# A change to a kernel

A Trainium2 kernel in raw Bass. Each change is traced through the code before it is run; then its result is given, and at the end why.

## The inputs

From the reference program:

~~~python
kernel_name = 'mk_decoder_preln_d2_seqx_r4_8e0d24'
~~~

The reference program's inputs, by name, type and shape:

~~~text
x: float32 [16, 256, 256]
ctx_1024: float32 [16, 256, 256]
L0_attn_ln1_w: float32 [256]
L0_attn_mu_r: float32 [256]
L0_attn_mu_k: float32 [256]
L0_attn_mu_v: float32 [256]
L0_attn_mu_w: float32 [256]
L0_attn_mu_g: float32 [256]
L0_attn_Wr: float32 [256, 256]
L0_attn_Wk: float32 [256, 256]
L0_attn_Wv: float32 [256, 256]
L0_attn_Wg: float32 [256, 256]
L0_attn_Wo: float32 [256, 256]
L0_attn_w0: float32 [256]
L0_attn_wA: float32 [256, 64]
L0_attn_wB: float32 [64, 256]
L0_attn_u: float32 [16, 16]
L0_attn_gn_w: float32 [16, 16]
L0_attn_gn_b: float32 [16, 16]
L0_attn_ln2_w: float32 [256]
L0_attn_ffn_w1: float32 [256, 1024]
L0_attn_ffn_w2: float32 [1024, 256]
L0_xattn_ln_gamma: float32 [256]
L0_xattn_ln_beta: float32 [256]
L0_xattn_w_q: float32 [256, 1024]
L0_xattn_w_kv: float32 [256, 2048]
L0_xattn_w_out: float32 [1024, 256]
L0_xattn_b_out: float32 [256]
L0_xattn_gate: float32 [1]
L0_ffn_clip_x: float32 [1]
L0_ffn_clip_down: float32 [1]
L0_ffn_w_gate: float32 [704, 256]
L0_ffn_w_up: float32 [704, 256]
L0_ffn_w_down: float32 [256, 704]
L1_attn_A_log: float32 [16]
L1_attn_B: float32 [16, 256]
L1_attn_C: float32 [256, 16]
L1_attn_D: float32 [256]
L1_attn_W_delta: float32 [256, 256]
L1_attn_b_delta: float32 [256]
L1_xattn_W: float32 [256, 256]
L1_xattn_b: float32 [256]
L1_ffn_weight_q: int8 [256, 256]
L1_ffn_weight_scale: float32 [256]
L1_ffn_bias: float32 [256]
~~~

## The kernel

This version passes the check below. Parts that the changes do not touch are left out, as marked.

~~~python
from contextlib import ExitStack
import concourse.bass as bass
from concourse import mybir
F32 = mybir.dt.float32
BF16 = mybir.dt.bfloat16
ALU = mybir.AluOpType
ACT = mybir.ActivationFunctionType
AX = mybir.AxisListType.X
P = 128
ROUND = 12582912.0
EPS_LN = 1e-5
EPS_RMS = 1e-6
# ... lines 13 to 18 left out
    def __init__(self, sem, per=1):
        self.sem, self.per = sem, per
    def at(self, b, n=None):
        return self.sem, b * self.per + (self.per if n is None else n)
class Ring:
    def __init__(self, banks, full, free, uses):
        self.banks, self.full, self.free = banks, full, free
        n = len(banks)
        self.place = {use: (i % n, i // n) for i, use in enumerate(uses)}
        self.count = [len(range(k, len(uses), n)) for k in range(n)]
    def tile(self, use):
        return self.banks[self.place[use][0]]
    def full_sem(self, use):
        return self.full[self.place[use][0]]
    def free_sem(self, use):
        return self.free[self.place[use][0]]
    def filled(self, use, b):
        k, i = self.place[use]
        return self.full[k], b * self.count[k] + i + 1
    def emptied(self, use, b):
        k, i = self.place[use]
        return self.free[k], b * self.count[k] + i + 1
    def first(self, use, b):
        return self.place[use][1] == 0 and not later(b)
    def clear(self, use, b):
        k, i = self.place[use]
        return self.free[k], b * self.count[k] + i
class Chain:
    def __init__(self, eng, sem):
        self.eng, self.sem, self.total, self.base, self.n = eng, sem, 0, 0, 0
# ... lines 49 to 66 left out
    def link(self, ins):
        self.mark(ins)
        self.wait()
class Core:
# ... lines 71 to 74 left out
    def bank(self, name, dt=F32):
        return self.ctx.enter_context(self.nc.psum_tensor(f"{self.tag}_{name}", [P, 512], dt))
    def sem(self, name):
        return self.ctx.enter_context(self.nc.semaphore(f"{self.tag}_{name}"))
    def flag(self, name, per=1):
        return Flag(self.sem(name), per)
    def ring(self, name, n, uses):
        return Ring([self.bank(f"{name}{k}") for k in range(n)],
                    [self.sem(f"{name}{k}_full") for k in range(n)],
                    [self.sem(f"{name}{k}_free") for k in range(n)], uses)
# ... lines 85 to 88 left out
def make_identity(pool, ident, zeroed, made):
    pool.memset(ident[:], 0.0).then_inc(zeroed, 1)
    pool.wait_ge(zeroed, 1)
    pool.affine_select(out=ident[:], in_=ident[:], compare_op=ALU.not_equal, fill=1.0, base=0,
                       pattern=[[-1, P]], channel_multiplier=1).then_inc(made, 1)
def pass_a(nc, w, x_d, ctx_d, x2_d, y2_d, v_d, amax_col):
    B, T, D = x_d.shape
    H = w["L0_attn_u"].shape[0]
    DK = D // H
    LORA = w["L0_attn_wA"].shape[1]
    FF = w["L0_attn_ffn_w1"].shape[1]
    INNER = w["L0_xattn_w_q"].shape[1]
    DH = 64
    XH = INNER // DH
    C = D // P
    TT = T // P
    HP = P // DK
    FC = FF // P
    IC = INNER // P
    HG = 4
    with ExitStack() as ctx:
        m = Core(nc, ctx, "a")
        sb, sem, flag = m.sb, m.sem, m.flag
        wr, wk, wv, wg, wo = (sb(n, [P, C, D]) for n in ("wr", "wk", "wv", "wg", "wo"))
        wA = sb("wA", [P, C, LORA])
        wB = sb("wB", [LORA, D])
        w1 = sb("w1", [P, C, FF])
        w2 = sb("w2", [P, FC, D])
        wq = sb("wq", [P, C, INNER])
        wkv = sb("wkv", [P, C, 2 * INNER])
        wout = sb("wout", [P, IC, D])
        vec_rows = sb("vec_rows", [11 * C, P])
# ... lines 121 to 126 left out
        ident = sb("ident", [P, P])
        head_of = sb("head_of", [P, HP])
        u_head = sb("u_head", [P, C, HP, DK])
        center = sb("center", [P, P])
        spread = sb("spread", [P, DK, P])
# ... lines 132 to 145 left out
        state = [sb(f"state{f}", [P, DK, T]) for f in range(C)]
        rS = sb("rS", [P, DK, T])
        mix = {n: rS[:, 2 * k:2 * k + 2, :] for k, n in enumerate("rkvwg")}
        o, og = (sb(n, [P, TT * H, DK]) for n in ("o", "og"))
        osq = og
        osum, ovar, orstd = (sb(n, [P, TT * H]) for n in ("osum", "ovar", "orstd"))
        xq = sb("xq", [P, TT, D])
        oT, z, hz, hzT = (sb(n, [P, TT, D]) for n in ("oT", "z", "hz", "hzT"))
        qst = sb("qst", [P, TT, 6])
        qmv = sb("qmv", [P, TT, 2])
        qvar, qrstd = sb("qvar", [P, TT]), sb("qrstd", [P, TT])
        gT = sb("gT", [P, FC, T])
        cx, cxT = sb("cx", [P, TT, D]), sb("cxT", [P, C, T])
        xqT, xkT = sb("xqT", [P, IC, T]), sb("xkT", [P, IC, T])
        xv = sb("xv", [P, TT, INNER])
# ... lines 161 to 167 stand in the diff
        wait_pad = sb("wait_pad", [P, 1])
        R = m.ring("R", 2, ["hT", "lo", "v", "k", "w", "r", "g", "c"])
# ... lines 170 to 177 stand in the diff
        zeroed, ones_set, const_made = sem("zeroed"), sem("ones_set"), sem("const_made")
        folded = sem("folded")
        tanh_gate = sem("tanh_gate")
# ... lines 181 to 187 stand in the diff
        out_done = flag("out_done", 32)
        var_f, rstd_f, h_done = flag("var_f"), flag("rstd_f"), flag("h_done")
        dx_done, mix_done = flag("dx_done"), flag("mix_done", 5)
        d_done, rk_done = flag("d_done"), flag("rk_done")
        kv_done = flag("kv_done", C)
        scan_done = flag("scan_done", C)
        rS_done = flag("rS_done", C)
        rS_used = flag("rS_used", C - 1)
        osq_done, ovar_done, orstd_done, og_done, gate_done = (
# ... lines 197 to 203 stand in the diff
                 (wo, "L0_attn_Wo", C), (wA, "L0_attn_wA", C), (w1, "L0_attn_ffn_w1", C), (w2, "L0_attn_ffn_w2", FC),
                 (wq, "L0_xattn_w_q", C), (wkv, "L0_xattn_w_kv", C), (wout, "L0_xattn_w_out", IC)]
        vectors = [("ln1_w", "L0_attn_ln1_w"), ("mu_r", "L0_attn_mu_r"), ("mu_k", "L0_attn_mu_k"),
                   ("mu_v", "L0_attn_mu_v"), ("mu_w", "L0_attn_mu_w"), ("mu_g", "L0_attn_mu_g"), ("w0", "L0_attn_w0"),
                   ("ln2_w", "L0_attn_ln2_w"), ("gamma", "L0_xattn_ln_gamma"), ("beta", "L0_xattn_ln_beta")]
        N_LOADS = 16 * (len(loads) + 1 + len(vectors) + 1 + 4)
        def col(name, f):
            return cols[:, COL[name], f:f + 1]
        block = ctx.enter_context(nc.Block())
        @block.sync
        def _(sp):
# ... lines 215 to 238 left out
            def spread_v(b):
# ... lines 240 to 242 left out
                for f in range(C):
# ... lines 244 to 246 left out
                    src = src.unsqueeze(1).to_broadcast([HP, DK, DK * T])
                    sp.dma_start(state[f][:].rearrange("p j t -> p (j t)"), src).then_inc(vb_in[f].sem, 16)
            def store(a):
                sp.wait_ge(*y2_done.at(a))
                sp.dma_start(rows_of(x2_d, a), x2[:]).then_inc(out_done.sem, 16)
# ... lines 252 to 270 left out
        def _(pool):
            steps = Chain(pool, pool_step)
            make_identity(pool, ident, zeroed, const_made)
            pool.memset(head_of[:], 1.0).then_inc(ones_set, 1)
            pool.wait_ge(ones_set, 1)
            steps.link(pool.affine_select(out=head_of[:], in_=head_of[:], compare_op=ALU.is_ge, fill=0.0, base=0,
                                          pattern=[[-DK, HP]], channel_multiplier=1))
            pool.affine_select(out=head_of[:], in_=head_of[:], compare_op=ALU.is_ge, fill=0.0, base=DK - 1,
                               pattern=[[DK, HP]], channel_multiplier=-1).then_inc(const_made, 1)
# ... lines 280 to 291 left out
            def keys(b, f):
                pool.wait_ge(*R.emptied("k", b))
                pool.wait_ge(*vb_in[f].at(b))
                pool.tensor_tensor(state[f][:], state[f][:], kT[:, f, :].unsqueeze(1).to_broadcast([P, DK, T]),
# ... lines 296 to 306 left out
            def rest(a, b):
# ... lines 308 to 316 left out
                pool.tensor_tensor(z[:], xq[:], bout[:].unsqueeze(1).to_broadcast([P, TT, D]),
# ... lines 318 to 344 left out
        def _(act):
# ... lines 346 to 352 left out
            def evacuate(ring, use, b, dst, scale=1.0):
                act.wait_ge(*ring.filled(use, b))
                act.activation(dst, ring.tile(use)[:], ACT.Copy, scale=scale).then_inc(ring.free_sem(use), 1)
# ... lines 356 to 358 left out
            def turned_front(b):
# ... lines 360 to 366 left out
                ins.then_inc(R.free_sem("hT"), 1)
            def front_rest(b):
                act.wait_ge(*R.filled("lo", b))
                ins = act.activation(lo[:], R.tile("lo")[0:LORA, 0:T], ACT.Tanh)
                ins.then_inc(R.free_sem("lo"), 1)
# ... lines 372 to 374 left out
                evacuate(R, "v", b, vT[:])
# ... lines 376 to 378 left out
                evacuate(R, "k", b, kT[:])
# ... lines 380 to 382 left out
                for f in range(C):
                    ins = act.activation(dT[:, f, :], R.tile("w")[:, f * T:(f + 1) * T], ACT.Exp, bias=col("w0", f))
                    if f == C - 1:
                        ins.then_inc(R.free_sem("w"), 1)
# ... lines 387 to 390 left out
                evacuate(R, "r", b, rT[:])
# ... lines 392 to 395 left out
                act.activation(sg[:], R.tile("g")[:], ACT.Tanh, scale=0.5).then_inc(R.free_sem("g"), 1)
            def outputs_out(b):
                if later(b):
                    act.wait_ge(*O.filled("oR", b - 1))
                evacuate(O, "o", b, ocT[:])
            def rows_out(b):
                if later(b):
                    act.wait_ge(*og_done.at(b - 1))
                evacuate(O, "oR", b, o[:])
            def context(a):
                evacuate(A, "cxT", a, cxT[:])
                for n in range(4):
                    evacuate(A, f"k{n}", a, xkT[:, 2 * n:2 * n + 2, :])
            def values(a):
                for n in range(4):
                    evacuate(A, f"v{n}", a, xv[:, n // 2, (n % 2) * 512:(n % 2) * 512 + 512])
            def ffn(a):
# ... lines 413 to 416 left out
                ins.then_inc(A.free_sem("hzT"), 1)
                for n in range(4):
                    act.wait_ge(*A.filled(f"f{n}", a))
                    ins = act.activation(gT[:, 2 * n:2 * n + 2, :], A.tile(f"f{n}")[:], ACT.Gelu)
                    ins.then_inc(A.free_sem(f"f{n}"), 1)
            def queries(a):
# ... lines 423 to 426 left out
                ins.then_inc(A.free_sem("xnT"), 1)
                for n in range(4):
                    evacuate(A, f"q{n}", a, xqT[:, 2 * n:2 * n + 2, :], scale=DH ** -0.5)
            def softmax(a, n):
                act.wait_ge(*nmax_done.at(a, n + 1))
                for t in range(TT):
                    ins = act.activation(ex[n % 2][:, t, :], S.tile(f"s{n}")[:, t * T:(t + 1) * T], ACT.Exp,
                                         bias=nmax[:, n, t:t + 1], accum_out=esum[:, n, t:t + 1])
                ins.then_inc(ex_done.sem, 1)
            def turned(a, n):
                act.wait_ge(*A.filled(f"exT{n}", a))
# ... lines 438 to 454 stand in the diff
            def iteration(b):
                turned_front(b)
                context(b - 1)
                front_rest(b)
                rest(b - 1, b)
            def rest(a, b):
                evacuate(A, "oT", a, oT[:])
                values(a)
                ffn(a)
# ... lines 464 to 471 left out
        def _(dve):
# ... lines 473 to 509 left out
            def own_token(b):
# ... lines 511 to 514 left out
                dve.tensor_tensor(cvT[:], R.tile("c")[:].rearrange("p (c t) -> p c t", c=C), vT[:], ALU.mult
                                  ).then_inc(R.free_sem("c"), 1)
# ... lines 517 to 519 left out
            def scans(b, f, js):
                dve.wait_ge(*d_done.at(b))
                dve.wait_ge(*kv_done.at(b, f + 1))
                for j in js:
                    ins = dve.tensor_tensor_scan(state[f][:, j, :], dT[:, f, :], state[f][:, j, :], 0.0,
                                                 ALU.mult, ALU.add)
                if js[-1] == DK - 1:
                    ins.then_inc(scan_done.sem, 1)
                    dve.wait_ge(*scan_done.at(b, f + 1))
            def read_state(b, f, part=0, parts=1):
                dve.wait_ge(*R.emptied("r", b))
                if f >= 1:
                    dve.wait_ge(*rS_used.at(b, f))
                js = slice(part * DK // parts, (part + 1) * DK // parts)
                n = DK // parts
                ins = dve.tensor_tensor(rS[:, js, 1:T], state[f][:, js, 0:T - 1],
                                        rT[:, f, 1:T].unsqueeze(1).to_broadcast([P, n, T - 1]), ALU.mult)
                if part == parts - 1:
                    ins.then_inc(rS_done.sem, 1)
            def group_norm(b):
                dve.wait_ge(*osq_done.at(b))
                link(dve.tensor_reduce(osum[:], osq[:], AX, ALU.add))
                dve.tensor_scalar(ovar[:], osum[:], 1.0 / DK, EPS_GN, ALU.mult, ALU.add).then_inc(ovar_done.sem, 1)
                dve.wait_ge(*orstd_done.at(b))
                link(dve.tensor_tensor(o[:], o[:], orstd[:].unsqueeze(2).to_broadcast([P, TT * H, DK]), ALU.mult))
                o3 = o[:].rearrange("p (t h) j -> p t (h j)", t=TT)
                link(dve.tensor_tensor(o3, o3, gnw[:].unsqueeze(1).to_broadcast([P, TT, D]), ALU.mult))
                link(dve.tensor_tensor(o3, o3, gnb[:].unsqueeze(1).to_broadcast([P, TT, D]), ALU.add))
# ... lines 548 to 558 left out
            def ffn(a):
                dve.wait_ge(*A.filled("z", a))
                ins = dve.tensor_tensor(z[:], z[:], A.tile("z")[:].rearrange("p (t d) -> p t d", t=TT), ALU.add)
                ins.then_inc(A.free_sem("z"), 1)
# ... lines 563 to 571 left out
            def cross_norm(a):
                dve.wait_ge(*A.filled("y", a))
                dve.wait_ge(*xb_done.at(a))
                ins = dve.tensor_tensor(xq[:], xq[:], A.tile("y")[:].rearrange("p (t d) -> p t d", t=TT), ALU.add)
                ins.then_inc(A.free_sem("y"), 1)
                dve.wait_ge(*A.emptied("y", a))
                stats(xq, qst, qmv)
                dve.tensor_scalar(qvar[:], qmv[:, :, 1], 1.0 + EPS_LN, EPS_LN * EPS_LN, ALU.mult, ALU.add
                                  ).then_inc(var_q.sem, 1)
                dve.wait_ge(*rstd_q.at(a, 3))
                normalise(hz, xq, qmv, qrstd).then_inc(xn_done.sem, 1)
            def head_max(a, n):
# ... lines 584 to 598 stand in the diff
                if later(a):
                    dve.wait_ge(*out_done.at(a - 1))
                ins = dve.tensor_tensor(x2[:], A.tile("x2")[:].rearrange("p (t d) -> p t d", t=TT), z[:], ALU.add)
                ins.then_inc(A.free_sem("x2"), 1)
                dve.wait_ge(*A.emptied("x2", a))
                stats(x2, qst, qmv)
                dve.tensor_scalar(qvar[:], qmv[:, :, 1], EPS_LN, None, ALU.add).then_inc(var_q.sem, 1)
                dve.wait_ge(*rstd_q.at(a, 4))
                ins = normalise(y2, x2, qmv, qrstd)
# ... lines 608 to 617 left out
            heads_wide = head_of[:].unsqueeze(2).to_broadcast([P, HP, DK])
            for f in range(C):
                dve.tensor_scalar(u_head[:, f, :, :], heads_wide, col("u", f), None, ALU.mult).then_inc(folded, 1)
            dve.scalar_tensor_tensor(center[:].rearrange("p (h j) -> p h j", h=HP), heads_wide, -1.0 / DK,
                                     ident[:].rearrange("p (h j) -> p h j", h=HP), ALU.mult, ALU.add
                                     ).then_inc(folded, 1)
            for j in range(DK):
                ins = dve.tensor_scalar(spread[:, j, :].rearrange("p (h j) -> p h j", h=HP), heads_wide, -1.0 / DK,
                                        None, ALU.mult)
            link(ins)
            for j in range(DK):
                ins = dve.tensor_scalar(spread[:, j, :].rearrange("p (h j) -> p h j", h=HP)[:, :, j], head_of[:],
                                        1.0 - 1.0 / DK, None, ALU.mult)
# ... lines 631 to 633 left out
            dve.tensor_scalar(wout[:], wout[:], tgate[:], None, ALU.mult).then_inc(folded, 1)
            dve.tensor_scalar(bout[:], bout[:], tgate[:], None, ALU.mult).then_inc(folded, 1)
            front(0)
            mixes(0)
            gate_(0)
            own_token(0)
            clear_first(0)
            for f in range(C):
                scans(0, f, range(DK))
                read_state(0, f)
# ... lines 644 to 663 stand in the diff
                if b is not None:
                    gate_(b)
                    own_token(b)
                    clear_first(b)
                ffn(a)
                if b is not None:
                    scans(b, 0, range(DK))
                    read_state(b, 0)
                cross_norm(a)
# ... lines 673 to 685 left out
        def _(pe):
            def claim(ring, use, b):
                if not ring.first(use, b):
                    pe.wait_ge(*ring.clear(use, b))
            def turn(ring, use, b, src):
                claim(ring, use, b)
                for f in range(C):
                    for t in range(TT):
                        ins = pe.transpose(ring.tile(use)[:, f * T + t * P:f * T + (t + 1) * P],
                                           src[:, t, f * P:(f + 1) * P], ident[:])
                ins.then_inc(ring.full_sem(use), 1)
            def to_cols(ring, use, b, weight, act_cols, halves=C, first=0):
                claim(ring, use, b)
                for k in range(halves):
                    for kc in range(C):
                        ins = pe.matmul(ring.tile(use)[:, k * T:(k + 1) * T],
                                        lhsT=weight[:, kc, (first + k) * P:(first + k + 1) * P],
                                        rhs=act_cols[:, kc, :], start=kc == 0, stop=kc == C - 1)
                ins.then_inc(ring.full_sem(use), 1)
            def to_rows(ring, use, b, act_cols, weight, chunks):
                claim(ring, use, b)
                for t in range(TT):
                    for kc in range(chunks):
                        ins = pe.matmul(ring.tile(use)[:, t * D:(t + 1) * D], lhsT=act_cols[:, kc, t * P:(t + 1) * P],
                                        rhs=weight[:, kc, :], start=kc == 0, stop=kc == chunks - 1)
                ins.then_inc(ring.full_sem(use), 1)
# ... lines 712 to 714 left out
            def front(b):
                pe.wait_ge(*mix_done.at(b, 1))
                claim(R, "lo", b)
                for kc in range(C):
                    ins = pe.matmul(R.tile("lo")[0:LORA, 0:T], lhsT=wA[:, kc, :], rhs=mix["w"][:, kc, :],
                                    start=kc == 0, stop=kc == C - 1)
                ins.then_inc(R.full_sem("lo"), 1)
# ... lines 722 to 726 left out
                claim(R, "w", b)
# ... lines 728 to 730 left out
                ins.then_inc(R.full_sem("w"), 1)
# ... lines 732 to 734 left out
                to_rows(R, "g", b, mix["g"], wg, C)
                pe.wait_ge(*rk_done.at(b))
                claim(R, "c", b)
# ... lines 738 to 741 left out
                ins.then_inc(R.full_sem("c"), 1)
            def outputs(b, f):
                pe.wait_ge(*rS_done.at(b, f + 1))
                if f == 0:
                    claim(O, "o", b)
# ... lines 747 to 749 left out
                for j in range(DK):
                    ins = pe.matmul(dst, lhsT=spread[:, j, :], rhs=rS[:, j, :], start=False, stop=j == DK - 1)
                ins.then_inc(O.full_sem("o") if f == C - 1 else rS_used.sem, 1)
            def turn_outputs(b):
                pe.wait_ge(*O.emptied("o", b))
                for t in range(TT):
                    for f in range(C):
                        ins = pe.transpose(O.tile("oR")[:, t * D + f * P:t * D + (f + 1) * P],
                                           ocT[:, f, t * P:(t + 1) * P], ident[:])
                ins.then_inc(O.full_sem("oR"), 1)
# ... lines 760 to 765 left out
            def values(a, parts):
                for n in parts:
                    claim(A, f"v{n}", a)
                    t, half = divmod(n, 2)
                    for kc in range(C):
                        ins = pe.matmul(A.tile(f"v{n}")[:], lhsT=cxT[:, kc, t * P:(t + 1) * P],
                                        rhs=wkv[:, kc, INNER + half * 512:INNER + (half + 1) * 512],
                                        start=kc == 0, stop=kc == C - 1)
                    ins.then_inc(A.full_sem(f"v{n}"), 1)
            def out_projection(a):
                pe.wait_ge(*A.emptied("oT", a))
                to_rows(A, "z", a, oT, wo, C)
# ... lines 778 to 780 left out
            def ffn(a):
# ... lines 782 to 788 left out
                to_rows(A, "y", a, gT, w2, FC)
# ... lines 790 to 795 left out
            def scores(a, n):
# ... lines 797 to 799 left out
                    pe.wait_ge(*A.emptied("k2", a))
                    pe.wait_ge(*A.emptied("k3", a))
                if n >= 2:
                    pe.wait_ge(*ex_done.at(a, n - 1))
                elif later(a):
                    pe.wait_ge(*ex_done.at(a - 1, XH - 1 + n))
                k, at = n // 2, (n % 2) * DH
                for t in range(TT):
                    ins = pe.matmul(S.tile(f"s{n}")[:, t * T:(t + 1) * T], lhsT=xqT[at:at + DH, k, t * P:(t + 1) * P],
# ... lines 809 to 855 stand in the diff
            pe.wait_ge(folded, N_FOLDED)
            turn_front(0)
            front(0)
            outputs(0, 0)
            outputs(0, 1)
            turn_outputs(0)
            def rest(a, b):
                turn_gated(a)
                values(a, (0,))
# ... lines 865 to 881 left out
def pass_bc(nc, w, ctx_d, x2_d, y2_d, y2_max, out_d):
    B, T, D = ctx_d.shape
    IM = w["L0_ffn_w_gate"].shape[0]
    NS = w["L1_attn_A_log"].shape[0]
    C = D // P
    TT = T // P
    IC = -(-IM // P)
    IL = IM - (IC - 1) * P
    PAIRS = B // 2
    TP = 2 * T
    rows_in = [P] * (IC - 1) + [IL]
    with ExitStack() as ctx:
        m = Core(nc, ctx, "c")
        sb = m.sb
        hid = sb("hid", [P, IC, B * T])
        hid_max = sb("hid_max", [P, 1])
        wgT, wuT = sb("wgT", [P, C, IM], BF16), sb("wuT", [P, C, IM], BF16)
        wdT = sb("wdT", [P, IC, D], BF16)
        gs, us, ds = sb("gs", [P, IC]), sb("us", [P, IC]), sb("ds", [P, C])
# ... lines 901 to 906 left out
        ident, identb = sb("ident", [P, P]), sb("identb", [P, P], BF16)
# ... lines 908 to 910 left out
        with ExitStack() as ctx2:
            m2 = Core(nc, ctx2, "w")
            sb2 = m2.sb
            wg_r, wu_r = sb2("wg_r", [P, IC, D]), sb2("wu_r", [P, IC, D])
# ... lines 915 to 921 left out
            wg_q, wu_q = sb2("wg_q", [P, IC, D], BF16), sb2("wu_q", [P, IC, D], BF16)
            wd_q = sb2("wd_q", [P, C, IM], BF16)
            ginv, uinv, dinv = sb2("ginv", [P, IC]), sb2("uinv", [P, IC]), sb2("dinv", [P, C])
# ... lines 925 to 931 left out
            W = m2.ring("W", 4, [f"g{i}" for i in range(IC)] + [f"u{i}" for i in range(IC)]
                        + [f"d{i}" for i in range(IC)] + ["wq", "delta", "wx", "b", "c", "vec", "dsrow"])
# ... lines 934 to 936 left out
            def _(sp):
                for r, name in ((wg_r, "L0_ffn_w_gate"), (wu_r, "L0_ffn_w_up")):
                    full = (IC - 1) * P
                    sp.dma_start(r[:, 0:IC - 1, :], w[name][0:full, :].rearrange("(c p) n -> p c n", p=P)
                                 ).then_inc(loaded, 16)
                    sp.dma_start(r[0:IL, IC - 1, :], w[name][full:IM, :]).then_inc(loaded, 16)
# ... lines 943 to 953 left out
            def _(pool):
                make_identity(pool, ident, zeroed, made)
# ... lines 956 to 961 left out
            def _(act):
# ... lines 963 to 965 left out
                def evacuate(use, dst, src):
                    act.wait_ge(*W.filled(use, 0))
                    act.activation(dst, src, ACT.Copy).then_inc(W.free_sem(use), 1)
                for name, dst in (("g", wgT), ("u", wuT)):
                    for i, n in enumerate(rows_in):
                        t = W.tile(f"{name}{i}")[:].bitcast(BF16)[:, 0:C * P].rearrange("p (c n) -> p c n", c=C)
                        evacuate(f"{name}{i}", dst[:, :, i * P:i * P + n], t[:, :, 0:n])
                for i, n in enumerate(rows_in):
                    evacuate(f"d{i}", wdT[0:n, i, :], W.tile(f"d{i}")[:].bitcast(BF16)[0:n, 0:D])
                evacuate("wq", wqT[:].rearrange("p c n -> p (c n)"), W.tile("wq")[:].bitcast(BF16)[:, 0:C * D])
                evacuate("delta", wdeltaT[:].rearrange("p c n -> p (c n)"), W.tile("delta")[:])
                evacuate("wx", wxT[:].rearrange("p c n -> p (c n)"), W.tile("wx")[:])
                evacuate("b", bT[:].rearrange("p c n -> p (c n)"), W.tile("b")[:, 0:C * NS])
                evacuate("c", cT[:], W.tile("c")[0:NS, 0:D])
                evacuate("vec", cols[:], W.tile("vec")[:, 0:2 * C])
                evacuate("dsrow", dsrow[:], W.tile("dsrow")[:, 0:D])
            @block.vector
            def _(dve):
                steps = Chain(dve, step)
                link = steps.link
                for r in (wg_r, wu_r):
                    dve.memset(r[IL:P, IC - 1, :], 1.0).then_inc(cleared, 1)
                dve.memset(hid[IL:P, IC - 1, :], 0.0)
                dve.memset(hid_max[:], 0.0)
                dve.wait_ge(made, 1)
                dve.tensor_copy(identb[:], ident[:]).then_inc(bf_ident, 1)
# ... lines 992 to 995 left out
                for r, q, s, i in ((wg_r, wg_q, gs, ginv), (wu_r, wu_q, us, uinv), (wd_r, wd_q, ds, dinv)):
# ... lines 997 to 999 left out
                    link(dve.reciprocal(i[:], s[:]))
# ... lines 1001 to 1005 left out
                for f in range(C):
                    ins = dve.tensor_scalar(dsdiag[:, f, :], ident[:], ds[:, f:f + 1], None, ALU.mult)
# ... lines 1008 to 1012 left out
                link(dve.reciprocal(sig[:], sig[:]))
# ... lines 1014 to 1016 left out
                link(dve.reciprocal(inv[:, 0:1], scale[:, 0:1]))
# ... lines 1018 to 1020 left out
            def _(pe):
                def claim(use):
                    if not W.first(use, 0):
                        pe.wait_ge(*W.clear(use, 0))
                pe.wait_ge(bf_ident, 1)
                pe.wait_ge(quantised, 3)
                for name, q in (("g", wg_q), ("u", wu_q)):
                    for i in range(IC):
                        claim(f"{name}{i}")
# ... lines 1030 to 1032 left out
                        ins.then_inc(W.full_sem(f"{name}{i}"), 1)
                for i, n in enumerate(rows_in):
                    claim(f"d{i}")
# ... lines 1036 to 1038 left out
                    ins.then_inc(W.full_sem(f"d{i}"), 1)
                for use, src, idn, cast in (("wq", wq_b, identb, True), ("delta", wdelta_r, ident, False),
                                            ("wx", wx_r, ident, False)):
                    claim(use)
# ... lines 1043 to 1047 left out
                    ins.then_inc(W.full_sem(use), 1)
                claim("b")
                for f in range(C):
                    ins = pe.transpose(W.tile("b")[:, f * NS:(f + 1) * NS], b_r[:, f * P:(f + 1) * P],
                                       ident[0:NS, 0:NS])
                ins.then_inc(W.full_sem("b"), 1)
                claim("c")
                for f in range(C):
                    ins = pe.transpose(W.tile("c")[0:NS, f * P:(f + 1) * P], c_r[:, f, :], ident[:])
                ins.then_inc(W.full_sem("c"), 1)
                claim("vec")
                pe.transpose(W.tile("vec")[:, 0:2 * C], vec_r[:], ident[0:2 * C, 0:2 * C]
                             ).then_inc(W.full_sem("vec"), 1)
                claim("dsrow")
# ... lines 1062 to 1066 left out
                ins.then_inc(W.full_sem("dsrow"), 1)
        with ExitStack() as ctx2:
# ... lines 1069 to 1075 left out
            G = m2.ring("G", 3, [f"g{i}" for i in range(IC)])
            U = m2.ring("U", 3, [f"u{i}" for i in range(IC)])
            y_in, yf_done, yq_done = m2.flag("y_in", 16), m2.flag("yf_done"), m2.flag("yq_done")
# ... lines 1079 to 1091 left out
            def _(act):
                def pair(g):
                    if later(g):
                        act.wait_ge(*U.filled(f"u{IC - 1}", g - 1))
                    act.wait_ge(*Tq.filled("yq", g))
                    act.activation(yqT[:].rearrange("p c t -> p (c t)"), Tq.tile("yq")[:].bitcast(BF16), ACT.Copy
                                   ).then_inc(Tq.free_sem("yq"), 1)
                    for i, n in enumerate(rows_in):
# ... lines 1100 to 1102 left out
                        elif later(g):
                            act.wait_ge(*U.emptied(f"u{IC - 2 + i}", g - 1))
                        act.activation(silu[i % 2][0:n, :], G.tile(f"g{i}")[0:n, :], ACT.Silu, scale=gs[0:n, i:i + 1]
                                       ).then_inc(G.free_sem(f"g{i}"), 1)
# ... lines 1107 to 1110 left out
            def _(dve):
# ... lines 1112 to 1120 left out
                def at(g, n):
                    return slice(g * n, (g + 1) * n) if isinstance(g, int) else bass.ds(g * n, n)
                def hidden(g):
                    for i, n in enumerate(rows_in):
                        dve.wait_ge(*U.filled(f"u{i}", g))
                        dve.wait_ge(*G.emptied(f"g{i}", g))
                        dve.scalar_tensor_tensor(hid[0:n, i, at(g, TP)], U.tile(f"u{i}")[0:n, :], us[0:n, i:i + 1],
                                                 silu[i % 2][0:n, :], ALU.mult, ALU.mult
                                                 ).then_inc(U.free_sem(f"u{i}"), 1)
                def largest(g):
                    for k in range(3):
                        dve.wait_ge(*U.emptied(f"u{IC - 3 + k}", g))
# ... lines 1133 to 1149 left out
                link(dve.reciprocal(inv[:, 1:2], scale[:, 1:2]))
# ... lines 1151 to 1156 left out
            def _(pe):
                def claim(ring, use, b):
                    if not ring.first(use, b):
                        pe.wait_ge(*ring.clear(use, b))
                def pair(g):
                    pe.wait_ge(*yq_done.at(g))
                    claim(Tq, "yq", g)
# ... lines 1164 to 1168 left out
                    ins.then_inc(Tq.full_sem("yq"), 1)
                    pe.wait_ge(*Tq.emptied("yq", g))
                    for i, n in enumerate(rows_in):
                        for ring, use, wt in ((G, f"g{i}", wgT), (U, f"u{i}", wuT)):
                            claim(ring, use, g)
                            for kc in range(C):
                                ins = pe.matmul(ring.tile(use)[0:n, :], lhsT=wt[:, kc, i * P:i * P + n],
                                                rhs=yqT[:, kc, :], start=kc == 0, stop=kc == C - 1)
                            ins.then_inc(ring.full_sem(use), 1)
# ... lines 1178 to 1180 left out
        with ExitStack() as ctx2:
            m2 = Core(nc, ctx2, "d")
            sb2, flag = m2.sb, m2.flag
            x2, x3, x4, x5 = (sb2(n, [P, TT, D]) for n in ("x2", "x3", "x4", "x5"))
            hr, hq = sb2("hr", [P, IC, T]), sb2("hq", [P, IC, T], BF16)
# ... lines 1186 to 1190 left out
            ex = sb2("ex", [P, TT, T])
            nmax, esum, erec = (sb2(n, [P, TT]) for n in ("nmax", "esum", "erec"))
# ... lines 1193 to 1201 left out
            R2 = m2.ring("R2", 3, ["cxT", "y2T", "q", "s", "pT", "pv"])
            R3 = m2.ring("R3", 2, ["yqT", "out"])
            x2_in, cx_in, out_done = flag("x2_in", 16), flag("cx_in", 16), flag("out_done", 16)
            var_done = [flag(f"var_done{k}") for k in range(3)]
            rstd_done = [flag(f"rstd_done{k}") for k in range(3)]
            hr_done, hq_done, x3_done, y1_done = flag("hr_done"), flag("hq_done"), flag("x3_done"), flag("y1_done")
            zl_done, sp_done = flag("zl_done"), flag("sp_done")
            dA_done, hs_done, dy_done, r_done = flag("dA_done"), flag("hs_done"), flag("dy_done"), flag("r_done")
            n2_done, max_done, ex_done = flag("n2_done"), flag("max_done"), flag("ex_done")
            yq_done, rb_done, o6_done = flag("yq_done"), flag("rb_done"), flag("o6_done")
# ... lines 1212 to 1228 left out
            def _(sp):
                def body(b1, b2, b3):
                    if b1 is not None:
                        if later(b1):
                            sp.wait_ge(*x3_done.at(b1 - 1))
                        sp.dma_start(x2[:], rows_of(x2_d, b1)).then_inc(x2_in.sem, 16)
                    if b2 is not None:
                        if later(b2):
                            sp.wait_ge(*R2.filled("pv", b2 - 1))
# ... lines 1238 to 1244 left out
            def _(pool):
# ... lines 1246 to 1248 left out
                def body(b1, b2, b3):
                    if b3 is not None:
# ... lines 1251 to 1253 left out
                        pool.tensor_tensor(rb[:], x5[:], bias[:].unsqueeze(1).to_broadcast([P, TT, D]), ALU.add
# ... lines 1255 to 1257 left out
                    if b1 is not None:
                        power(0, b1)
                        pool.wait_ge(*y1_done.at(b1))
                        pool.tensor_tensor(dy[:], y1[:], dvec[:].unsqueeze(1).to_broadcast([P, TT, D]), ALU.mult
# ... lines 1262 to 1271 left out
            def _(act):
                steps = Chain(act, astep)
                def evacuate(ring, use, b, dst, cast=False):
                    act.wait_ge(*ring.filled(use, b))
                    src = ring.tile(use)[:].bitcast(BF16)[:, 0:C * T] if cast else ring.tile(use)[:]
                    act.activation(dst[:].rearrange("p c t -> p (c t)"), src, ACT.Copy).then_inc(ring.free_sem(use), 1)
                def soft_plus(b):
# ... lines 1279 to 1287 left out
                    ins.then_inc(R1.free_sem("z"), 1)
# ... lines 1289 to 1291 left out
                def decay(b):
# ... lines 1293 to 1296 left out
                    act.activation(dlt[:], R1.tile("dd")[0:NS, T:2 * T], ACT.Copy).then_inc(R1.free_sem("dd"), 1)
                def body(b1, b2, b3):
                    if b2 is not None:
                        evacuate(R2, "cxT", b2, cxT)
                    if b3 is not None:
                        evacuate(R3, "yqT", b3, yqT, cast=True)
                    if b2 is not None:
                        evacuate(R2, "y2T", b2, y2T)
# ... lines 1305 to 1308 left out
                        ins.then_inc(R2.free_sem("q"), 1)
                    if b1 is not None:
                        evacuate(R1, "y1T", b1, y1T)
                    if b2 is not None:
                        act.wait_ge(*max_done.at(b2))
                        for t in range(TT):
                            ins = act.activation(ex[:, t, :], R2.tile("s")[:, t * T:(t + 1) * T], ACT.Exp,
                                                 bias=nmax[:, t:t + 1], accum_out=esum[:, t:t + 1])
                        ins.then_inc(R2.free_sem("s"), 1)
# ... lines 1318 to 1320 left out
                    if b2 is not None:
                        evacuate(R2, "pT", b2, pT)
# ... lines 1323 to 1326 left out
            def _(dve):
# ... lines 1328 to 1354 left out
                def down(b):
# ... lines 1356 to 1358 left out
                    dve.tensor_tensor(x3[:], rows(R1.tile("down")), dsrow[:].unsqueeze(1).to_broadcast([P, TT, D]),
                                      ALU.mult).then_inc(R1.free_sem("down"), 1)
                    dve.wait_ge(*R1.emptied("down", b))
                    dve.wait_ge(*x2_in.at(b))
                    dve.tensor_tensor(x3[:], x3[:], x2[:], ALU.add).then_inc(x3_done.sem, 1)
                    dve.wait_ge(*x3_done.at(b))
                    stats(0, x3)
                def scan(b):
                    dve.wait_ge(*R1.filled("bx", b))
                    dve.wait_ge(*R1.emptied("dd", b))
                    dve.tensor_tensor(dbx[:], R1.tile("bx")[0:NS, 0:T], dlt[:], ALU.mult
                                      ).then_inc(R1.free_sem("bx"), 1)
# ... lines 1371 to 1374 left out
                def body(b1, b2, b3):
# ... lines 1376 to 1381 left out
                    if b3 is not None:
# ... lines 1383 to 1385 left out
                        link(dve.reciprocal(yinv[:], yscale[:]))
# ... lines 1387 to 1400 left out
                    if b3 is not None:
# ... lines 1402 to 1407 left out
                        ins.then_inc(R3.free_sem("out"), 1)
# ... lines 1409 to 1420 left out
                    if b2 is not None:
                        dve.wait_ge(*R2.emptied("s", b2))
                        link(dve.reciprocal(erec[:], esum[:]))
                        dve.wait_ge(*R2.filled("pv", b2))
                        for t in range(TT):
                            ins = dve.scalar_tensor_tensor(x5[:, t, :], R2.tile("pv")[:, t * D:(t + 1) * D],
                                                           erec[:, t:t + 1], x4[:, t, :], ALU.mult, ALU.add)
                        ins.then_inc(R2.free_sem("pv"), 1)
                        dve.wait_ge(*R2.emptied("pv", b2))
                    if b1 is not None:
# ... lines 1431 to 1433 left out
                        dve.tensor_tensor(x4[:], rows(R1.tile("yo")), res[:], ALU.add
                                          ).then_inc(R1.free_sem("yo"), 1)
# ... lines 1436 to 1438 left out
            def _(pe):
                def claim(ring, use, b):
                    if not ring.first(use, b):
                        pe.wait_ge(*ring.clear(use, b))
                def turn(ring, use, b, src, idn=ident, cast=False):
                    claim(ring, use, b)
# ... lines 1445 to 1449 left out
                    ins.then_inc(ring.full_sem(use), 1)
                def to_cols(ring, use, b, weight, act_cols):
                    claim(ring, use, b)
                    for k in range(C):
                        for kc in range(C):
                            ins = pe.matmul(ring.tile(use)[:, k * T:(k + 1) * T],
                                            lhsT=weight[:, kc, k * P:(k + 1) * P],
                                            rhs=act_cols[:, kc, :], start=kc == 0, stop=kc == C - 1)
                    ins.then_inc(ring.full_sem(use), 1)
                def to_rows(ring, use, b, act_cols, weight, ks):
                    claim(ring, use, b)
                    for t in range(TT):
                        for kc, n in enumerate(ks):
                            ins = pe.matmul(ring.tile(use)[:, t * D:(t + 1) * D],
                                            lhsT=act_cols[0:n, kc, t * P:(t + 1) * P], rhs=weight[0:n, kc, :],
                                            start=kc == 0, stop=kc == len(ks) - 1)
                    ins.then_inc(ring.full_sem(use), 1)
                def small(ring, use, b, parts):
# ... lines 1468 to 1472 left out
                    ins.then_inc(ring.full_sem(use), 1)
                def body(b1, b2, b3):
# ... lines 1475 to 1506 left out
                    if b1 is not None:
# ... lines 1508 to 1514 left out
                        ins.then_inc(R1.full_sem("yo"), 1)
                rounds(pe, body)
def build(nc, w, out):
    x_d, ctx_d = w["x"], w["ctx_1024"]
    B, T, D = x_d.shape
# ... lines 1520 to 1542 left out
~~~

## The check

Each version is built for the chip and then run in the instruction-level simulator with its race detector on. The run must end, and the outputs must be finite and agree with the reference within bounds. A version can fail by a data race, a semaphore race, a deadlock, NaN or inf, wrong values, a read of memory that it has not written, or a refusal by the build. The simulator fills memory that was never written with NaN and refuses most reads of bytes that still belong to an earlier tile.

## Change 1, to the kernel above

~~~diff
--- before.py
+++ after.py
@@ -161,7 +161,6 @@
         ex = [sb(f"ex{k}", [P, TT, T]) for k in range(2)]
         exT = [sb(f"exT{k}", [P, TT, T]) for k in range(2)]
         nmax, esum, erec = (sb(n, [P, XH, TT]) for n in ("nmax", "esum", "erec"))
-        xo = gT[:].rearrange("p c (a d) -> p (c a d)", a=1).rearrange("p (k n) -> p k n", k=TT)
         xoT = xqT
         x2, y2 = sb("x2", [P, TT, D]), sb("y2", [P, TT, D])
         amax1 = sb("amax1", [P, 1])
@@ -170,8 +169,7 @@
         O = m.ring("O", 1, ["o", "oR"])
         A = m.ring("A", 2, ["cxT"] + [f"k{n}" for n in range(4)] + ["oT", "v0", "z", "v1", "v2", "v3", "hzT"]
                    + [f"f{n}" for n in range(4)] + ["y", "xnT"]
-                   + [f"q{n}" for n in range(4)] + [f"exT{n}" for n in range(XH)]
-                   + [f"xoT{n}" for n in range(4)] + ["x2"])
+                   + [f"q{n}" for n in range(4)] + [f"exT{n}" for n in range(XH)] + ["x2"])
         S = m.ring("S", 2, [f"s{n}" for n in range(XH)])
         V = m.ring("V", 1, [f"pv{n}" for n in range(XH // HG)])
         loaded = sem("loaded")
@@ -181,7 +179,7 @@
         vec_turned, cols_made = sem("vec_turned"), sem("cols_made")
         N_CONST = 5
         N_FOLDED = C + 6
-        O_HEAD = 10
+        O_HEAD = 12
         x_in, xq_in, cx_in = flag("x_in", 16), flag("xq_in", 16), flag("cx_in", 16)
         v_out = flag("v_out", 16)
         vb_in = [flag(f"vb_in{f}", 16) for f in range(C)]
@@ -197,7 +195,7 @@
             flag(n) for n in ("osq_done", "ovar_done", "orstd_done", "og_done", "gate_done"))
         var_q, rstd_q = flag("var_q", 4), flag("rstd_q", 4)
         hz_done, xz_done, xn_done, xb_done = (flag(n) for n in ("hz_done", "xz_done", "xn_done", "xb_done"))
-        nmax_done, ex_done = flag("nmax_done", XH), flag("ex_done", XH)
+        nmax_done, ex_done, scaled = flag("nmax_done", XH), flag("ex_done", XH), flag("scaled", XH)
         y2_done = flag("y2_done")
         dve_step, pool_step = sem("dve_step"), sem("pool_step")
         loads = [(wr, "L0_attn_Wr", C), (wk, "L0_attn_Wk", C), (wv, "L0_attn_Wv", C), (wg, "L0_attn_Wg", C),
@@ -438,17 +436,18 @@
                 ins = act.activation(exT[n % 2][:], A.tile(f"exT{n}")[:], ACT.Copy)
                 ins.then_inc(A.free_sem(f"exT{n}"), 1)
             def heads(a, b):
-                for n in range(XH + 1):
+                for n in range(XH + 4):
+                    if n >= HG + 3 and (n - 3) % HG == 0:
+                        q = (n - 3) // HG - 1
+                        evacuate(V, f"pv{q}", a, xoT[:, 2 * q:2 * q + 2, :])
+                    if 2 <= n < XH + 2:
+                        turned(a, n - 2)
                     if n < XH:
                         softmax(a, n)
-                    if n >= 1:
-                        turned(a, n - 1)
                     if b is not None and n == O_HEAD + 1:
                         outputs_out(b)
                     if b is not None and n == O_HEAD + 3:
                         rows_out(b)
-                for n in range(4):
-                    evacuate(A, f"xoT{n}", a, xoT[:, 2 * n:2 * n + 2, :])
             front(0)
             outputs_out(0)
             rows_out(0)
@@ -584,15 +583,13 @@
                 dve.wait_ge(*S.filled(f"s{n}", a))
                 dve.tensor_reduce(nmax[:, n, :], S.tile(f"s{n}")[:].rearrange("p (t k) -> p t k", t=TT), AX, ALU.max,
                                   negate=True).then_inc(nmax_done.sem, 1)
-            def head_out(a, q):
-                dve.wait_ge(*ex_done.at(a, HG * (q + 1)))
-                link(dve.reciprocal(erec[:, HG * q:HG * (q + 1), :], esum[:, HG * q:HG * (q + 1), :]))
-                dve.wait_ge(*V.filled(f"pv{q}", a))
-                ins = dve.tensor_tensor(
-                    xo[:, :, HG * q * DH:HG * (q + 1) * DH].rearrange("p t (h d) -> p h t d", h=HG),
-                    V.tile(f"pv{q}")[:].rearrange("p (h t d) -> p h t d", h=HG, t=TT),
-                    erec[:, HG * q:HG * (q + 1), :].unsqueeze(3).to_broadcast([P, HG, TT, DH]), ALU.mult)
-                ins.then_inc(V.free_sem(f"pv{q}"), 1)
+            def head_scale(a, n):
+                dve.wait_ge(*ex_done.at(a, n + 1))
+                link(dve.reciprocal(erec[:, n, :], esum[:, n, :]))
+                for t in range(TT):
+                    ins = dve.tensor_scalar(ex[n % 2][:, t, :], ex[n % 2][:, t, :], erec[:, n, t:t + 1], None,
+                                            ALU.mult)
+                ins.then_inc(scaled.sem, 1)
             def last_norm(a):
                 dve.wait_ge(*A.filled("x2", a))
                 dve.wait_ge(*xz_done.at(a))
@@ -644,20 +641,20 @@
             front(1)
             group_norm(0)
             def heads(a, b):
-                for n in range(XH):
-                    head_max(a, n)
+                for n in range(XH + 1):
+                    if n >= 1:
+                        head_scale(a, n - 1)
+                    if n < XH:
+                        head_max(a, n)
                     if b is not None:
-                        if n < 6:
-                            scans(b, 1, range(min(3 * n, DK), min(3 * n + 3, DK)))
+                        if n < 8:
+                            scans(b, 1, range(2 * n, 2 * n + 2))
                         elif n < O_HEAD:
-                            read_state(b, 1, n - 6, O_HEAD - 6)
+                            read_state(b, 1, n - 8, O_HEAD - 8)
                         elif n == O_HEAD + 1 and not is_last(b, B):
                             front(b + 1)
-                    if n % HG == 1 and n > HG:
-                        head_out(a, n // HG - 1)
                 if b is not None:
                     group_norm(b)
-                head_out(a, XH // HG - 1)
                 last_norm(a)
             def rest(a, b):
                 first_norm(a)
@@ -809,47 +806,44 @@
                                     rhs=xkT[at:at + DH, k, :], start=True, stop=True)
                 ins.then_inc(S.full_sem(f"s{n}"), 1)
             def turn_weights(a, n):
-                pe.wait_ge(*ex_done.at(a, n + 1))
+                pe.wait_ge(*scaled.at(a, n + 1))
                 turn(A, f"exT{n}", a, ex[n % 2])
             def weigh(a, n):
                 q, r = divmod(n, HG)
+                k, at = r // 2, (r % 2) * DH
                 pe.wait_ge(*A.emptied(f"exT{n}", a))
                 if n == 0:
                     pe.wait_ge(*A.emptied("v2", a))
                     pe.wait_ge(*A.emptied("v3", a))
                 if r == 0:
                     claim(V, f"pv{q}", a)
-                for t in range(TT):
-                    for kc in range(TT):
-                        ins = pe.matmul(V.tile(f"pv{q}")[:, (r * TT + t) * DH:(r * TT + t + 1) * DH],
-                                        lhsT=exT[n % 2][:, kc, t * P:(t + 1) * P], rhs=xv[:, kc, n * DH:(n + 1) * DH],
-                                        start=kc == 0, stop=kc == TT - 1)
+                for kc in range(TT):
+                    ins = pe.matmul(V.tile(f"pv{q}")[at:at + DH, k * T:(k + 1) * T], lhsT=xv[:, kc, n * DH:(n + 1) * DH],
+                                    rhs=exT[n % 2][:, kc, :], start=kc == 0, stop=kc == TT - 1)
                 if r == HG - 1:
                     ins.then_inc(V.full_sem(f"pv{q}"), 1)
+            def out_cross(a):
+                claim(A, "x2", a)
+                for t in range(TT):
+                    for kc in range(IC):
+                        if t == 0 and kc == IC - 2:
+                            pe.wait_ge(*V.emptied(f"pv{XH // HG - 1}", a))
+                        ins = pe.matmul(A.tile("x2")[:, t * D:(t + 1) * D], lhsT=xoT[:, kc, t * P:(t + 1) * P],
+                                        rhs=wout[:, kc, :], start=kc == 0, stop=kc == IC - 1)
+                ins.then_inc(A.full_sem("x2"), 1)
             def heads(a, b):
-                for n in range(XH + 2):
+                for n in range(XH + 3):
                     if n < XH:
                         scores(a, n)
-                    if 1 <= n <= XH:
-                        turn_weights(a, n - 1)
-                    if n >= 2:
-                        weigh(a, n - 2)
+                    if 2 <= n < XH + 2:
+                        turn_weights(a, n - 2)
+                    if n >= 3:
+                        weigh(a, n - 3)
                     if b is not None and n == O_HEAD:
                         outputs(b, 1)
                     if b is not None and n == O_HEAD + 2:
                         turn_outputs(b)
-                pe.wait_ge(*V.emptied(f"pv{XH // HG - 1}", a))
-                for n in range(4):
-                    claim(A, f"xoT{n}", a)
-                    for k in range(2):
-                        for t in range(TT):
-                            c0 = (2 * n + k) * P
-                            ins = pe.transpose(A.tile(f"xoT{n}")[:, k * T + t * P:k * T + (t + 1) * P],
-                                               xo[:, t, c0:c0 + P], ident[:])
-                    ins.then_inc(A.full_sem(f"xoT{n}"), 1)
-                pe.wait_ge(*A.emptied("xoT2", a))
-                pe.wait_ge(*A.emptied("xoT3", a))
-                to_rows(A, "x2", a, xoT, wout, IC)
+                out_cross(a)
             pe.wait_ge(loaded, N_LOADS)
             pe.wait_ge(const_made, N_CONST)
             pe.transpose(O.tile("o")[:, 0:11 * C], vec_rows[:], ident[0:11 * C, 0:11 * C]).then_inc(vec_turned, 1)
~~~

### Trace

1. The diff in order.
   - The view `xo` on `gT` goes; `xoT = xqT` stays.
   - Ring A loses `xoT0..3`.
   - `O_HEAD` goes from 10 to 12.
   - Semaphore `scaled` is new, per XH.
   - ACT `heads` runs XH+4 trips: V evacuated into `xoT`, `turned(n-2)` before `softmax(n)`.
   - DVE `head_out` becomes `head_scale`, in place on `ex`.
   - DVE `heads` runs XH+1 trips, with new scan and read_state steps.
   - PE `turn_weights` waits `scaled`; `weigh` writes V transposed; `out_cross` replaces the xo transposes and `to_rows`.
   - PE `heads` runs XH+3 trips.

2. Sizes. `x` is [16, 256, 256], so D = T = 256; C = D/128 and TT = T/128, so C = TT = 2, and row tiles `TT*D` and column tiles `C*T` fill 512 columns. Four evacuations of two chunks fill `xkT`, so IC = 8, INNER = 1024, XH = 16. The old scans reached at most 18 and had to end at DK-1, which fits DK = 16.

3. Scans and reads. New `range(2*n, 2*n+2)` for n = 0..7 covers 0..15, and n = 7 has `js[-1] == 15`, which gives the increment and wait. `read_state(b, 1, n - 8, 4)` at n = 8..11 covers four slices of 4, with `rS_done` at part 3. PE `outputs(b, 1)` at n = 12 waits for it. Coverage is complete.

4. Ring A. Uses: 5 + 7 + 4 + 2 + 4 + 16 + 1 = 39, so bank 0 has 20 and bank 1 has 19; x2 is index 38 on bank 0. Counts come from the list. exT0 is index 22, exT14 is 36, so `claim(A,"x2",a)` needs exT14 emptied (a*20+19), done by `turned(14)`. PE fills exT in list order, then x2. Each removed use lost its fill and its free together.

5. Does `softmax(n)` overwrite `ex[n%2]` before head n-2 is transposed? `turned(a, n-2)` comes earlier in the same ACT trip and waits `A.filled(exT{n-2})`, incremented by the last transpose, which itself followed `scaled`. Trip 2: turned(0), softmax(2). Trip 17: turned(15). For the next `a`, softmax(0) follows trips 16 and 17 of this one. Ordered, esum included.

6. Does `turned(n)` overwrite `exT[n%2]` while `weigh(n-2)` reads? PE issues weigh(n-2) in trip n+1 and turn_weights(n) in trip n+2. The Trainium skill's TensorE page states matmuls complete in program order, so the fill of exT{n} implies weigh(n-2) finished. For n = 2: weigh(0) in trip 3, transposes of head 2 in trip 4. Closed.

7. `head_scale`. `ex_done.at(a, n+1)` covers ex and esum of head n. The reciprocal is linked, so the [P,1] scalar is not read stale, a danger the skill's VectorE page warns of. The operands are fp32 in SBUF with identical in and out patterns. `scaled` is on the t = 1 instruction; t = 0 is ahead of it in the strict FIFO. Calls at n = 1..16 make 16 increments, matching per = XH. Every `ex` reader on PE waits `scaled.at(a, n+1)`. `nmax` of the next `a` is rewritten after DVE has seen `ex_done` for all heads.

8. The S banks. `scores(n)` still waits `ex_done.at(a, n-1)`, so softmax(n-2) has read its bank; head_max preceded that softmax through `nmax_done`.

9. Can the pipeline lock? Take n = 7. PE scores(7) needs softmax(5). ACT trip 5 needs turned(3), which needs turn_weights(3), PE trip 5, which needs scale(3), DVE trip 4. softmax(5) needs head_max(5), after scale(4), which needs softmax(4). Every edge points to earlier work. ACT trip 7 starts with pv0, filled by weigh(3) in PE trip 6; weigh(3) needs turned(3), ACT trip 5. PE trip 7 weigh(4) claims V after that evacuation and needs turned(4), ACT trip 6. First trips: PE issues scores(0) and scores(1) without any transposes; DVE maxes 0, scales 0 after softmax(0), maxes 1. Trip 2 of PE: scores(2) needs softmax(0), turn_weights(0) needs scale(0). No cycle.

10. The tail. PE trip 17 turns head 15, trip 18 weighs it. ACT evacuates at n = 7, 11, 15, 19, giving q = 0..3; range(20) includes 19. O work: outputs at PE 12, outputs_out at ACT 13, turn_outputs at PE 14, rows_out at ACT 15, each after its producer. DVE trip 13 `front(b+1)` has hidden lines; it writes through names not shown, and it still follows read_state and precedes group_norm. `mixes`, which writes views of rS, is a separate function and is not called in this loop.

11. Does writing `xoT`, the same bytes as `xqT`, destroy queries still needed? pv q writes chunks 2q and 2q+1; scores for head n read chunk n//2, so heads 4q..4q+3. The last of these is PE trip 4q+3, while V fills at trip 4q+6. For q = 0: scores(3) in trip 3, fill in trip 6. For q = 3: scores(15) in trip 15, fill in trip 18. The next `queries` writes after a q fill that follows out_cross on PE. The overlap is disjoint in time.

12. `weigh` layout. lhsT is xv [128, 64], rhs is exT[:, kc, :] [128 keys, 256 queries], output 64 x 256 at partition 0 or 64, columns k*256. Head n = 4q+r belongs in chunk 2q + r//2 at partition (r%2)*64, exactly `k, at`, and `wout` chunks follow that channel order. Output start 64 is a legal column tile. Does `start` damage a neighbouring head? The skill's PSUM page says it clears bits, not data, for bank x written quadrants. r = 2 clears quadrants 0 and 1 after r = 0 finished both kc, so its data stays. Each half is written before ACT reads the whole bank; claim blocks the next r = 0 until it is freed.

13. `out_cross`. At t = 0 chunks 0..5 are read before the pv3 wait. claim(V,"pv3") in weigh(12) waited a*4+3 frees, so pv0..2 have landed. kc = 6 waits for pv3 emptied, covering chunks 6 and 7, and t = 1 follows. The wait sits inside an open group in x2's bank, but no other matmul enters it. V free is now incremented only by ACT, once per use.

14. Removed waits. The xoT2 and xoT3 waits guarded xoT, replaced by V.emptied. `gT` has no late reader now: its next write follows f fills, after the PE read for y. xv rewrites follow v fills, later on PE than weigh. One added semaphore is small against the 256 on the core, of which some are reserved, and no SBUF tensor is added.

15. Forecast: the riskiest access is ACT writing `xoT` over live `xqT`; `act.wait_ge(*ring.filled(use, b))` on pv q, behind scores(4q+3) in PE order, closes it. No fault was found in the printed lines; the residue is the hidden front and pool code beside the moved O_HEAD. A pass is expected.

Verdict before the run: it passes the check (chance of passing: 90 in 100).

### Result

The version passed the check.

## Why change 1 passed

A near version failed with a data race:

~~~text
PsumBankConflict: PSUM bank conflict (core 0): Activation READ(a_pv) and the earlier PE WRITE(a_pv) both use PSUM bank 7, partitions 0-31, and nothing orders them: the earlier instruction is PE instruction #234 and engine Activation is only synchronized with PE instructions through #232.
Prior Instruction I-2765 :  PE Matmult out=[dt.float32@a_pv_set+256:[[512, 64], [1, 256]]] in=[dt.float32@a_exT0_set+256:[[512, 128], [1, 256]], dt.float32@a_xv_set+1152:[[2048, 128], [1, 64]]] start_tensor_calc=False stop_tensor_calc=True tile_size=(128, 64) tile_position=(0, 0) 
[cut]
~~~

From that version to this one (the hunks that bear on the fault; one other is left out):

~~~diff
--- before.py
+++ after.py
@@ -171,7 +172,5 @@
                    + [f"q{n}" for n in range(4)] + [f"exT{n}" for n in range(XH)] + ["x2"])
         S = m.ring("S", 2, [f"s{n}" for n in range(XH)])
-        pv = m.bank("pv")
-        V = Ring([pv[:, k * T:(k + 1) * T] for k in range(2)], [sem(f"V{k}_full") for k in range(2)],
-                 [sem(f"V{k}_free") for k in range(2)], [f"pv{n}" for n in range(IC)])
+        V = m.ring("V", 1, [f"pv{n}" for n in range(XH // HG)])
         loaded = sem("loaded")
         zeroed, ones_set, const_made = sem("zeroed"), sem("ones_set"), sem("const_made")
@@ -439,10 +438,11 @@
             def heads(a, b):
                 for n in range(XH + 4):
+                    if n >= HG + 3 and (n - 3) % HG == 0:
+                        q = (n - 3) // HG - 1
+                        evacuate(V, f"pv{q}", a, xoT[:, 2 * q:2 * q + 2, :])
                     if 2 <= n < XH + 2:
                         turned(a, n - 2)
                     if n < XH:
                         softmax(a, n)
-                    if n >= 5 and n % 2 == 1:
-                        evacuate(V, f"pv{(n - 5) // 2}", a, xoT[:, (n - 5) // 2, :])
                     if b is not None and n == O_HEAD + 1:
                         outputs_out(b)
@@ -810,22 +810,23 @@
                 turn(A, f"exT{n}", a, ex[n % 2])
             def weigh(a, n):
-                k, at = n // 2, (n % 2) * DH
+                q, r = divmod(n, HG)
+                k, at = r // 2, (r % 2) * DH
                 pe.wait_ge(*A.emptied(f"exT{n}", a))
                 if n == 0:
                     pe.wait_ge(*A.emptied("v2", a))
                     pe.wait_ge(*A.emptied("v3", a))
-                if n % 2 == 0:
-                    claim(V, f"pv{k}", a)
+                if r == 0:
+                    claim(V, f"pv{q}", a)
                 for kc in range(TT):
-                    ins = pe.matmul(V.tile(f"pv{k}")[at:at + DH, :], lhsT=xv[:, kc, n * DH:(n + 1) * DH],
+                    ins = pe.matmul(V.tile(f"pv{q}")[at:at + DH, k * T:(k + 1) * T], lhsT=xv[:, kc, n * DH:(n + 1) * DH],
                                     rhs=exT[n % 2][:, kc, :], start=kc == 0, stop=kc == TT - 1)
-                if n % 2 == 1:
-                    ins.then_inc(V.full_sem(f"pv{k}"), 1)
+                if r == HG - 1:
+                    ins.then_inc(V.full_sem(f"pv{q}"), 1)
             def out_cross(a):
                 claim(A, "x2", a)
                 for t in range(TT):
                     for kc in range(IC):
-                        if t == 0 and kc >= IC - 2:
-                            pe.wait_ge(*V.emptied(f"pv{kc}", a))
+                        if t == 0 and kc == IC - 2:
+                            pe.wait_ge(*V.emptied(f"pv{XH // HG - 1}", a))
                         ins = pe.matmul(A.tile("x2")[:, t * D:(t + 1) * D], lhsT=xoT[:, kc, t * P:(t + 1) * P],
                                         rhs=wout[:, kc, :], start=kc == 0, stop=kc == IC - 1)
~~~

The easiest break is bank `pv`: PE writes head outputs there while ACT copies finished ones out. In this version V has one whole bank. The fill comes only at `if r == HG - 1:` in `weigh`, so when ACT passes `ring.filled` all four heads are written. PE's next write waits at `if r == 0: claim(V, f"pv{q}", a)` for ACT's free, a wait of a*4+q. `out_cross` reads the last chunks only after `V.emptied` of pv3.

The near version cut one bank into two ring slots, `pv[:, k * T:(k + 1) * T]`, each with its own semaphores. Its claim for pv1 did not cover a read of pv0. The message shows PE writing `a_pv_set+256` on partitions 0 to 63 from `a_xv_set+1152`. That is 1024 + 2*64, so kc = 1 of head 2, in slot 1. The ACT read, likely the pv0 copy, is ordered only through #232. That fits the transposes for exT3, which ACT's `turned` had waited for; the two matmuls of head 2 follow.

The rule is from the message and the PSUM page alike: a conflict is judged by bank and 32-partition quadrant, not by column. The page adds that disjoint columns still collide on the chip. The near version on a chip was not run.

The trace in hindsight. The forecast was right. Step 12 decided it: "claim blocks the next r = 0 until it is freed", with each half written before ACT reads the whole bank. That is the order the near version lacked, and step 13 adds the pv3 wait in `out_cross`. Step 15 ranked the `xoT` over `xqT` overlap as riskiest; the near run points to the `pv` bank. The recount gives 39 uses of A, split 20 and 19, x2 at index 38, V evacuated at trips 7, 11, 15 and 19, and `scaled` raised 16 times. Steps 10 and 15 leaned on the left-out `front` and pool lines; the pass settles that doubt for the simulator only.

To carry over. When a PSUM ring is re-cut, check that no two slots with separate full and free semaphores lie in one bank on the same quadrants, since a claim on one slot does not order PE's write against another engine's read of its neighbour.
